# A change to a kernel

A Trainium2 kernel in raw Bass. Each change is traced through the code before it is run; then its result is given, and at the end why.

## The inputs

From the reference program:

~~~python
kernel_name = 'mk_flamingo_gated_d1_seqx_r8_77eb4d'
~~~

The reference program's inputs, by name, type and shape:

~~~text
x: float32 [8, 256, 128]
ctx_1024: float32 [8, 256, 128]
g_xattn: float32 [1]
g_ffn: float32 [1]
L0_xattn_Wq: float32 [128, 128]
L0_xattn_bq: float32 [128]
L0_xattn_Wk: float32 [128, 128]
L0_xattn_bk: float32 [128]
L0_xattn_Wv: float32 [128, 128]
L0_xattn_bv: float32 [128]
L0_xattn_Wo: float32 [128, 128]
L0_xattn_bo: float32 [128]
L0_ffn_Wqkv: float32 [6, 128, 3072]
L0_ffn_q_scale: float32 [6, 64]
L0_ffn_k_scale: float32 [6, 64]
L0_ffn_Wo: float32 [6, 1024, 128]
L0_ffn_ln_g: float32 [6, 128]
L0_ffn_ln_b: float32 [6, 128]
L0_ffn_W1: float32 [6, 128, 682]
L0_ffn_b1: float32 [6, 682]
L0_ffn_W2: float32 [6, 341, 128]
L0_ffn_b2: float32 [6, 128]
~~~

## The kernel

This version passes the check below. Parts that the changes do not touch are left out, as marked.

~~~python
from contextlib import ExitStack
import numpy as np
import concourse.bass as bass
from concourse import mybir
F32 = mybir.dt.float32
BF16 = mybir.dt.bfloat16
ALU = mybir.AluOpType
ACT = mybir.ActivationFunctionType
AX = mybir.AxisListType
P = 128
B, T = 8, 256
NT = T // P
# ... lines 13 to 19 left out
WIN = 32
# ... lines 21 to 24 left out
CH = 4
CW = 512
MASKED = -1.0e30
FREE = 1
EPS = 1e-5
BIG = 32 * 1024
def shape_constants():
# ... lines 32 to 37 left out
    scale = (base[None, :] ** ((t - T // 2) / f(WIN // 2))[:, None]).astype(f)
    cos, sin = np.cos(fr).T, np.sin(fr).T
    scale = scale.T
    sign = np.concatenate([-sin, sin])
    both = lambda a: np.concatenate([a, a])
    cq, sq = both(cos * scale), sign * both(scale)
    ck, sk = both(cos / scale), sign / both(scale)
# ... lines 45 to 72 left out
    c128 = np.concatenate([np.eye(P, dtype=f), np.full((P, P), 1.0 / P, f),
                           np.eye(P) - np.full((P, P), 1.0 / P, f), np.full((P, 1), EPS), flat(sumsel),
                           flat(xones), hmask, parts, mask_c, id32], 1).astype(f)
    return {"c_rot": flat(rot), "c_sel": np.ascontiguousarray(c128), "c_rsel": flat(rsel), "c_onehot": flat(onehot)}
C_PARTS = [("ident", P), ("mean", P), ("center", P), ("eps", 1), ("sumsel", 4 * 32), ("xones", 128), ("hmask", 4), ("parts", 2), ("mask_c", 2 * P), ("id32", WIN)]
def gated_flamingo(nc, x, ctx_in, xw, xvec, wn, wo, w1, w2, vec, c_rot, c_sel, c_rsel, c_onehot, out):
    with ExitStack() as st:
        def sb(name, shape, dt=F32):
            return st.enter_context(nc.sbuf_tensor(name, shape, dt))
        def sem(name):
            return st.enter_context(nc.semaphore(name))
        width = sum(w for _, w in C_PARTS)
        sel = sb("sel", [P, width])
        part, at = {}, 0
        for name, w in C_PARTS:
            part[name] = sel[:, at:at + w]
            at += w
        ident, mean_w, hmask = part["ident"], part["mean"], part["hmask"]
        sumsel = part["sumsel"].rearrange("p (j m) -> p j m", j=4)
        xones = part["xones"].rearrange("p (j m) -> p j m", j=4)
# ... lines 93 to 98 left out
        x1 = sb("x1", [P, B, T])
        xs = sb("xs", [P, B, T + 1])
# ... lines 101 to 103 left out
        big = sb("big", [P, BIG])
        used = [0]
        def view(cols, *shape, dt=F32):
            a = big[:, used[0]:used[0] + cols]
            used[0] += cols
            if dt == BF16:
                a = a.bitcast(BF16)
            names = "abcd"[:len(shape)]
            return a.rearrange(f"p ({' '.join(names)}) -> p {' '.join(names)}", **dict(zip(names, shape)))
        xtok = view(2 * P, NT, P)
        ctok = view(2 * P, NT, P)
        xhat = view(2 * P, NT, P)
        bst = sb("bst", [P, NT, 6])
        bag = sb("bag", [P, NT, 2])
        tv = sb("tv", [P, 5, NT])
        xhT = view(T, 1, T)[:, 0, :]
        cT = view(T, 1, T)[:, 0, :]
        qT = view(T, 1, T)[:, 0, :]
        kT = view(T, 1, T)[:, 0, :]
        kS = view(T, 1, T)[:, 0, :]
        vS = view(T, 1, T)[:, 0, :]
        kTb = view(T // 2, 1, T, dt=BF16)[:, 0, :]
        qpad = view(4 * T, 4, T)
        qpadb = view(4 * T // 2, 4, T, dt=BF16)
        vpad = view(NT * H * 32, NT, H, 32)
        xP = view(8 * 2 * T, 8, 2, T)
        xrd = view(T, 1, T)[:, 0, :]
        xo = view(T, 1, T)[:, 0, :]
        xo2 = view(T, 1, T)[:, 0, :]
        xproj = view(T, 1, T)[:, 0, :]
        stage_sel = view(UNITS * P, UNITS, P)
# ... lines 135 to 145 stand in the diff
        sT = one()
        sq = view(8 * T, 8, T)
        qs = view(UNITS * T, UNITS, T)
        rot = view(UNITS * T, UNITS, T)
        hat = view(UNITS * T, UNITS, T)
        pr_ = view(2 * 2 * 512, 2, 8, 2 * KW)
        pts = view(4 * 512, 4, 512)
        v2 = view(4 * 2 * 512, 4, 2, 512)
        dn2, dn4 = view(512 * 2, 2, 16, 32), view(256 * 2, 2, 16, 16)
        on = view(2 * 2 * 512, 2, 8, 2 * D)
        osb = view(PAIRS * T, PAIRS, T)
        n_s, n_y, n_t, n_r, n_z = one(), one(), one(), one(), one()
        half = lambda: view(T // 2, 1, T, dt=BF16)[:, 0, :]
        n_hi, n_mid, n_parts = half(), half(), half()
        s2, xc, sq2, y0, y1, xn = one(), one(), one(), one(), one(), one()
        gt = view(3 * T, 3, T)
        assert used[0] <= BIG
        used[0] = 0
        otok = view(B * 2 * P, B, 2, P)
# ... lines 165 to 176 left out
        w2_sb = sb("w2_sb", [P, 3, P])
        ps = st.enter_context(nc.psum_tensor("ps", [P, 8, 512], F32))
        s_first, s_const, s_w, s_wv, s_wo, s_wf, s_x = (
            sem(n) for n in ("s_first", "s_const", "s_w", "s_wv", "s_wo", "s_wf", "s_x"))
        s_out = [sem("s_out0"), sem("s_out1")]
        cast, gate, zero = sem("cast"), sem("gate"), sem("zero")
        xst, xln, xhat_d, xtr, xev, xpr, xqk, xvp, xpad, xpadb, xs_d, xmax = (
            sem(n) for n in ("xst", "xln", "xhat_d", "xtr", "xev", "xpr", "xqk", "xvp", "xpad", "xpadb", "xs_d", "xmax"))
        xv_d, xkb, xkt, xchain = sem("xv_d"), sem("xkb"), sem("xkt"), sem("xchain")
        x_go, x_pool = sem("x_go"), sem("x_pool")
        xmt, xmr, xsc, xex, xav, xrd_d, xo_d, xwo, xres = (
            sem(n) for n in ("xmt", "xmr", "xsc", "xex", "xav", "xrd_d", "xo_d", "xwo", "xres"))
        turned = sem("turned")
        rot_d, pool_go, added = sem("rot_d"), sem("pool_go"), [sem(f"added{g}") for g in range(4)]
        vcur, tabs, shifted, proj, sq_d, vp, vev, veven, radd, sums, ss_d, ln_d, y_d, r_d, rb, hat_d = (
            sem(n) for n in ("vcur", "tabs", "shifted", "proj", "sq_d", "vp", "vev", "veven", "radd", "sums", "ss_d", "ln_d",
                             "y_d", "r_d", "rb", "hat_d"))
        sc_d, max_d, sub_d, ex_d, den_d, rinv_d, pt_d, ptev, ov_d, on_d, ot_d, oev, wo_d, x_d, w_go, s_go, vf_free, y2_d, den_h, den_s = (
# ... lines 195 to 202 stand in the diff
        gx, tr_o, ev_o = sem("gx"), sem("tr_o"), sem("ev_o")
        xv_q, xv_k, xv_v, xv_o, g_x, g_f = (xv[:, i:i + 1] for i in range(6))
        CASTS = 4
        x_tok = x.rearrange("(b n p) d -> b p n d", b=B, p=P)
        c_tok = ctx_in.rearrange("(b n p) d -> b p n d", b=B, p=P)
        o_tok = out.rearrange("(b n p) d -> b p n d", b=B, p=P)
        hd = [4 * (i % 4) + i // 4 for i in range(H)]
        ORDER = [*range(0, 4), *range(8, 12), *range(4, 8), *range(12, 16)]
        HATS = [i // 2 + PAIRS // 2 * (i % 2) for i in range(PAIRS)]
        PE_PLAN = [(x_[0], int(x_[1:])) for x_ in """
            S0 F1 k0 k1 S1 k2 F2 T0 k3 T1 k4 g1 W0 W1 k5 T2 k6 T3 F4 k7 U0 U1 g3 W2 W3 V0 V1 V2 V3 U2 O0 O1 F5
            R0 O2 O3 R1 R2 U3 O4 R3 R4 O5 F6 R5 O6 R6 O7 F7 R7""".split()]
        ACT_PLAN = [(x_[0], int(x_[1:])) for x_ in """
            s0 s1 x0 F1 s2 F2 s3 t0 t1 s4 x1 F3 s5 t2 s6 t3 s7 u0 n0 v0 v1 F4 v2 u1 v3 u2 F5 u3""".split()]
        DVE_PLAN = [(x_[0], int(x_[1:])) for x_ in """
            X0 X1 D0 D1 c0 d0 c1 X2 d1 D2 c2 d2 X3 f0 D3 f1 c3 f2 d3 c4 f3 d4 Z0 c5 d5 Y0 c6 d6 n0 c7 Z1 d7 Y1
            N1 N2 N3 N4 N5 N6 H0 F5 H1 H2 H3 H4 F6 H5 e0 H6 F7 H7""".split()]
        POOL_PLAN = [(x_[0], int(x_[1:])) for x_ in """
            A0 F0 Z0 m0 Z1 m1 m2 m3""".split()]
        def share(plan, A, Bh, F, a_kinds, b_kinds, f_kinds):
            return [x_ for x_ in plan if x_[0] in a_kinds * A + b_kinds * Bh + f_kinds * F]
# ... lines 224 to 232 left out
        def pipeline(eng, body, layer_start=None, layer_second=None, outputs=None):
# ... lines 234 to 264 left out
        def _(eng):
# ... lines 266 to 274 left out
            with eng.Fori(1, B) as b:
                eng.wait_ge(xtr, b * 6 + FREE)
# ... lines 277 to 300 left out
            with eng.Fori(1, L) as l:
# ... lines 302 to 304 left out
                eng.wait_ge(vp, l * (B * 4) + FREE)
                load_values(l)
                eng.wait_ge(wo_d, l * B + FREE)
                eng.dma_start(wo_sb[:, :, :], wo[bass.ds(l, 1)].rearrange("a p j n -> p (a j) n")).then_inc(s_wo, 16)
                swaps(eng.snap(l * B))
                eng.wait_ge(fo, l * B + FREE)
# ... lines 311 to 321 left out
        def _(eng):
            eng.sem_inc(den_d, FREE)
            eng.memset(vpad, 0.0).then_inc(zero, 1)
            eng.memset(mcol[:, :, :], 0.0).then_inc(zero, 1)
            eng.memset(xs[:, :, 0:1], 0.0).then_inc(zero, 1)
            eng.memset(zeros[:, :, :], 0.0).then_inc(zero, 1)
            eng.wait_ge(s_first, 16 * 3)
            eng.wait_ge(s_const, 16 * 4)
            eng.tensor_copy(onehot[:, :, :], stage_hot).then_inc(cast, 1)
            eng.tensor_copy(id32[:, :], part["id32"]).then_inc(cast, 1)
            eng.tensor_copy(mask_cb[:, :, :].rearrange("p a k -> p (a k)"), part["mask_c"]).then_inc(cast, 1)
            eng.tensor_copy(rselb[:, :, :], stage_sel).then_inc(cast, 1)
            eng.wait_ge(zero, 4)
            def cross_body(b, X1, X2, X3):
                if X2:
                    eng.wait_ge(xv_d, b)
                    if X3:
                        eng.wait_ge(xav, b * 4 - 4)
                    eng.sem_inc(x_pool, 1)
                    vsrc = vS.rearrange("p (n a j d) -> p n a j d", n=NT, a=4, j=4)
                    vdst = vpad.rearrange("p n (a j) (m d) -> p n a j m d", j=4, m=4)
                    for n in range(NT):
# ... lines 344 to 355 stand in the diff
                        return eng.tensor_tensor(dst, src, zeros[rows, :, :], ALU.add)
                    return eng.tensor_copy(dst, src)
                for kind, i in share(POOL_PLAN, A, Bh, F, "Am", "Z", "F"):
                    if kind == "A":
                        if not first:
                            eng.wait_ge(fx, it + (1 - B) + FREE)
                        eng.wait_ge(vp, it * 4 + FREE)
                        if Bh:
                            eng.wait_ge(den_d, it * 2 - 2 + FREE)
                        for rows, off in ((slice(0, 64), 1), (slice(64, P), 0)):
                            copy(sT[rows, :].rearrange("p (a t) -> p a t", a=1), xs[rows, seq(b, 0), off:off + T], rows).then_inc(shifted, 1)
                    if kind == "F":
                        eng.wait_ge(fmean, it - 2 + FREE)
                        eng.wait_ge(x_d, it - 1 + FREE)
                        if not A:
                            eng.wait_ge(den_d, it * 2 - 2 + FREE)
                        for rows, off in ((slice(0, 64), 1), (slice(64, P), 0)):
                            copy(s2[rows, :].rearrange("p (a t) -> p a t", a=1), xs[rows, seq(b, 2), off:off + T], rows).then_inc(fsh, 1)
                    if kind == "Z":
# ... lines 375 to 377 left out
                        if F:
                            eng.wait_ge(fsh, it * 2 - 2)
                        w = pr_[:, i, :, :].rearrange("p g (r k) -> p (g r) k", r=2)
                        eng.tensor_tensor(dn2[:, i, :, :], w[:, :, 0:WIN], w[:, :, WIN:KW], ALU.add).then_inc(den_h, 1)
                        eng.wait_ge(den_h, it * 2 + (i - 1))
                        eng.tensor_tensor(dn4[:, i, :, :], dn2[:, i, :, 0:WIN // 2], dn2[:, i, :, WIN // 2:WIN], ALU.add).then_inc(den_d, 1)
                    if kind == "m":
                        src, at = qs[:, 4 * i:4 * i + 4, :], ORDER[4 * i]
                        eng.wait_ge(rot_d, it * PAIRS + (2 * i + 2))
                        eng.sem_inc(pool_go, 1)
                        for r in range(4):
                            to = 32 * (r ^ 1)
                            eng.dma_start(rot[to:to + 32, at:at + 4, :], src[32 * r:32 * r + 32], accum_op=ALU.add).then_inc(added[i], 16)
            pipeline(eng, body)
        @block.scalar
        def _(eng):
            eng.sem_inc(xmr, FREE)
            eng.wait_ge(s_first, 16 * 3)
# ... lines 396 to 402 stand in the diff
                        if n >= 8:
                            eng.wait_ge(xav, b * 4 + ((n - 8) // 4 + 1 - 4))
                        eng.activation(xP[:, n % 8, :, :], ps[:, 2 + n % 4, :].rearrange("p (a t) -> p a t", a=2),
                                       ACT.Exp).then_inc(xex, 1)
                if X1:
                    x1b = x1[:, b, :] if isinstance(b, int) else x1[:, bass.ds(b, 1), :].rearrange("p a t -> p (a t)")
                    eng.wait_ge(xtr, b * 6 + (2 + FREE))
                    eng.activation(x1b, ps[:, 0, 0:T], ACT.Copy).then_inc(xev, 1)
                    eng.wait_ge(xtr, b * 6 + (4 + FREE))
# ... lines 412 to 417 stand in the diff
                    eng.wait_ge(xln, b * 2 + 1)
# ... lines 419 to 424 stand in the diff
                def masked(j):
                    if X1:
                        eng.activation(qpad[:, j, :], qT, ACT.Copy, scale=hmask[:, j:j + 1]).then_inc(xpad, 1)
                if X2:
                    exps(4, 6)
                if X1:
                    eng.wait_ge(xqk, b * 2 + 2)
# ... lines 432 to 446 stand in the diff
                if X2:
                    exps(14, 16)
                if X1:
                    eng.wait_ge(xmt, b + 1)
# ... lines 451 to 465 stand in the diff
                        two = slice(2 * (i % 4), 2 * (i % 4) + 2)
                        eng.wait_ge(proj, it * PAIRS + (i + 1))
                        if i >= 4:
                            eng.wait_ge(sums, it * 2 + 1)
                        eng.activation(sq[:, two, :], ps[:, i % 2, :].rearrange("p (a t) -> p a t", a=2), ACT.Square).then_inc(sq_d, 1)
                    if kind == "n":
                        eng.wait_ge(ss_d, it + 1)
                        eng.activation(n_t, n_s, ACT.Ln).then_inc(ln_d, 1)
                        eng.wait_ge(ln_d, it + 1)
                        eng.activation(n_y, n_t, ACT.Exp, scale=-0.5).then_inc(y_d, 1)
                        eng.wait_ge(y_d, it + 1)
                        eng.activation(n_t, n_y, ACT.Square).then_inc(y2_d, 1)
                    if kind == "v":
                        eng.wait_ge(vp, it * 4 + (i + 1 + FREE))
                        if Bh:
                            eng.wait_ge(ov_d, it * 4)
                        eng.activation(v2[:, i, 1, :], ps[:, i % 2, :], ACT.Copy).then_inc(vev, 1)
                    if kind == "x":
                        eng.wait_ge(sub_d, it * 4 + (2 * i + 2 - 4))
                        chunk = pr_[:, i, :, :]
                        eng.activation(chunk, chunk, ACT.Exp).then_inc(ex_d, 1)
# ... lines 487 to 493 left out
                    if kind == "F" and i == 1:
                        eng.wait_ge(fmean, it - 1 + FREE)
                        eng.activation(sq2, ps[:, 3, 0:T], ACT.Square).then_inc(fsq, 1)
                    if kind == "F" and i == 2:
                        eng.wait_ge(fvar, it - 1)
                        eng.activation(y1, ps[:, 3, T:2 * T], ACT.Ln, bias=part["eps"]).then_inc(fln, 1)
                        eng.wait_ge(fln, it - 1)
                        eng.activation(y0, y1, ACT.Exp, scale=-0.5).then_inc(fy, 1)
                    if kind == "F" and i == 3:
                        eng.wait_ge(fxc, it - 1)
                        eng.activation(xn, xc, ACT.Identity, bias=vf[:, 5:6], scale=vf[:, 4:5]).then_inc(fxn, 1)
                    if kind == "F" and i == 4:
                        eng.wait_ge(fh, it * 3 - 5)
                        for j in range(2):
                            eng.activation(gt[:, j, :], ps[:, 3, j * T:j * T + T], ACT.Gelu, bias=vf[:, 9 + j:10 + j]).then_inc(fg, 1)
                    if kind == "F" and i == 5:
                        m = HC[2][1]
                        eng.wait_ge(fh, it * 3 - 4)
                        eng.activation(gt[0:m, 2, :], ps[0:m, 3, 0:T], ACT.Gelu, bias=vf[0:m, 11:12]).then_inc(fg, 1)
                        eng.preload_act_table_set("natural_log_exp_and_others")
            def outputs(first, last):
                for b in range(first, last):
                    eng.wait_ge(tr_o, b + 1)
                    eng.activation(otok[:, b, :, :], ps[:, b % 2, 0:T].rearrange("p (n d) -> p n d", n=NT),
                                   ACT.Copy).then_inc(ev_o, 1)
            pipeline(eng, body, outputs=outputs)
        @block.vector
        def _(eng):
            for s in (xres, on_d, fx, x_d):
# ... lines 523 to 528 stand in the diff
                    for n in range(NT):
                        eng.bn_stats(bst[:, n, :], xtok[:, n, :]).then_inc(chain, 1)
                    PER = 11
                    base = lambda c: b * PER + c
                    eng.wait_ge(chain, base(2))
                    eng.tensor_tensor(tv[:, 1, :], bst[:, :, 1], bst[:, :, 4], ALU.subtract).then_inc(chain, 1)
                    eng.tensor_tensor(tv[:, 2, :], bst[:, :, 2], bst[:, :, 5], ALU.add).then_inc(chain, 1)
                    eng.tensor_tensor(bag[:, 1, :], bst[:, :, 1], bst[:, :, 4], ALU.add).then_inc(chain, 1)
                    eng.wait_ge(chain, base(5))
                    eng.scalar_tensor_tensor(tv[:, 1, :], tv[:, 1, :], 0.25, tv[:, 1, :], ALU.mult, ALU.mult).then_inc(chain, 1)
                    eng.tensor_scalar(tv[:, 2, :], tv[:, 2, :], 1.0 / P, EPS, ALU.mult, ALU.add).then_inc(chain, 1)
                    eng.tensor_scalar(bag[:, 0, :], bag[:, 1, :], 0.5, None, ALU.mult).then_inc(chain, 1)
                    eng.wait_ge(chain, base(8))
                    eng.tensor_tensor(tv[:, 0, :], tv[:, 1, :], tv[:, 2, :], ALU.add).then_inc(xst, 1)
                if X3:
                    eng.wait_ge(xav, b * 4 - 4)
                    eng.reciprocal(xrd, ps[:, 7, 0:T]).then_inc(xrd_d, 1)
                    eng.wait_ge(xrd_d, b - 1)
                    eng.tensor_tensor(xo, ps[:, 6, 0:T], xrd, ALU.mult).then_inc(xchain, 1)
                    eng.wait_ge(xchain, b * 2 - 3)
                    eng.tensor_scalar(xo2, xo, xv_v, None, ALU.add).then_inc(xo_d, 1)
                if X1:
                    eng.wait_ge(xln, b * 2 + 2)
                    eng.tensor_tensor(tv[:, 3, :], tv[:, 2, :], tv[:, 2, :], ALU.mult).then_inc(chain, 1)
                    eng.wait_ge(chain, base(9))
                    eng.scalar_tensor_tensor(tv[:, 3, :], tv[:, 3, :], -0.5, tv[:, 0, :], ALU.mult, ALU.mult).then_inc(chain, 1)
                    eng.wait_ge(chain, base(10))
                    eng.scalar_tensor_tensor(tv[:, 4, :], tv[:, 3, :], 1.5, tv[:, 2, :], ALU.add, ALU.mult).then_inc(chain, 1)
                    eng.wait_ge(chain, base(11))
                    for n in range(NT):
                        eng.tensor_scalar(xhat[:, n, :], xtok[:, n, :], bag[:, 0, n:n + 1], tv[:, 4, n:n + 1],
                                          ALU.subtract, ALU.mult).then_inc(xhat_d, 1)
                if X3:
                    eng.wait_ge(xwo, b - 1)
                    eng.wait_ge(gate, 1)
                    eng.tensor_scalar(xproj, ps[:, 7, 0:T], xv_o, gates[:, 0:1], ALU.add, ALU.mult).then_inc(xchain, 1)
# ... lines 565 to 570 stand in the diff
                                      ALU.add, ALU.mult).then_inc(xqk, 1)
                    eng.tensor_scalar(kS, ps[:, 1, T:2 * T], xv_k, None, ALU.add).then_inc(xqk, 1)
                    eng.wait_ge(xpr, b * 4 + 4)
                    if X2:
                        eng.wait_ge(xvp, b * 8)
                    eng.tensor_copy(vS, ps[:, 0, 0:T]).then_inc(xv_d, 1)
                    eng.wait_ge(xqk, b * 2 + 1)
                    for j in range(4):
                        eng.tensor_scalar(qpadb[:, j, :], qT, hmask[:, j:j + 1], None, ALU.mult).then_inc(xpadb, 1)
                    for n in range(NT * PAIRS):
                        t_, pr = divmod(n, PAIRS)
                        eng.wait_ge(xs_d, b * (NT * PAIRS) + (n + 1))
                        at = 32 * (pr % 4) + 2 * (pr // 4)
                        eng.tensor_reduce(mcol[:, t_, at:at + 2], ps[:, n % 2, :].rearrange("p (a t) -> p a t", a=2),
# ... lines 585 to 610 stand in the diff
                    eng.wait_ge(rot_d, l * (B * PAIRS))
                eng.tensor_copy(va_c[:, :], src).then_inc(vcur, 1)
                eng.wait_ge(vcur, l + 1)
                for i in range(4):
                    eng.tensor_scalar(tab[:, i, :], rot_base[:, i, :], va_c[:, i:i + 1], None, ALU.mult).then_inc(tabs, 1)
            def layer_second(l, first):
                src = vecs[:, 0, :] if first else vecs[:, bass.ds(l, 1), :].rearrange("p a n -> p (a n)")
                if not first:
                    eng.wait_ge(fx, l * B + FREE)
                    eng.sem_inc(vf_free, 1)
                eng.tensor_copy(vf[:, :], src).then_inc(fvc, 1)
            def body(b, it, l, A, Bh, F, first):
                def norm_ffn(s):
                    if s == 0:
                        eng.wait_ge(fy, it - 1)
                        eng.scalar_tensor_tensor(y1, y0, -0.5, y0, ALU.mult, ALU.mult).then_inc(fchain, 1)
                        return
                    eng.wait_ge(fchain, it * 3 + (s - 6))
                    if s == 1:
                        eng.scalar_tensor_tensor(y1, ps[:, 3, T:2 * T], EPS, y1, ALU.add, ALU.mult).then_inc(fchain, 1)
                    if s == 2:
                        eng.scalar_tensor_tensor(y1, y1, 1.5, y0, ALU.add, ALU.mult).then_inc(fchain, 1)
                    if s == 3:
                        eng.tensor_tensor(xc, ps[:, 3, 0:T], y1, ALU.mult).then_inc(fxc, 1)
                def norm_heads(s):
                    if s == 6:
                        eng.wait_ge(nmid, it + 1)
                        eng.scalar_tensor_tensor(n_parts, n_mid, part["parts"][:, 1:2], n_z, ALU.mult, ALU.add).then_inc(r_d, 1)
                        return
                    if s == 1:
                        eng.wait_ge(y2_d, it + 1)
                        eng.scalar_tensor_tensor(n_t, n_t, -0.5, n_s, ALU.mult, ALU.mult).then_inc(nchain, 1)
                        return
                    eng.wait_ge(nchain, it * 4 + (s - 1))
                    if s == 2:
                        eng.scalar_tensor_tensor(n_r, n_t, 1.5, n_y, ALU.add, ALU.mult).then_inc(nchain, 1)
                    if s == 3:
                        eng.tensor_copy(n_hi, n_r).then_inc(nchain, 1)
                    if s == 4:
                        eng.scalar_tensor_tensor(n_z, n_hi, part["parts"][:, 0:1], n_r, ALU.mult, ALU.add).then_inc(nchain, 1)
                    if s == 5:
                        eng.tensor_copy(n_mid, n_z).then_inc(nmid, 1)
                def ffn(s):
                    f3 = it * 3 - 6
                    if s == 5:
                        m = HC[2][1]
                        eng.wait_ge(fh, f3 + 2)
                        eng.wait_ge(fg, it * 3 - 3)
                        eng.scalar_tensor_tensor(gt[0:m, 2, :], ps[0:m, 3, T:2 * T], vf[0:m, 8:9], gt[0:m, 2, :], ALU.add,
                                                 ALU.mult).then_inc(fu, 1)
                    if s == 6:
                        eng.wait_ge(fh, f3 + 3)
                        for j in range(2):
                            eng.scalar_tensor_tensor(gt[:, j, :], ps[:, 3, j * T:j * T + T], vf[:, 6 + j:7 + j],
                                                     gt[:, j, :], ALU.add, ALU.mult).then_inc(fu, 1)
                    if s == 7:
                        eng.wait_ge(fo, it - 1 + FREE)
                        xb = xs[:, seq(b, 2), 1:T + 1]
                        eng.scalar_tensor_tensor(xb, ps[:, 3:4, 0:T], vf[:, 12:13], xb, ALU.add, ALU.add).then_inc(fx, 1)
                if A:
                    eng.wait_ge(tabs, l * 4 + 4)
                if F:
                    eng.wait_ge(fvc, l if isinstance(b, int) else l + 1)
                for kind, i in share(DVE_PLAN, A, Bh, F, "cdnNH", "XDZYe", "Ff"):
# ... lines 675 to 680 stand in the diff
                        ffn(i)
                    if kind == "f":
                        norm_ffn(i)
                    if kind in "cd":
                        k = ORDER[2 * i] // PAIRS
                        bank = ps[:, i % 2, :].rearrange("p (a t) -> p a t", a=2)
                        eng.wait_ge(sq_d, it * PAIRS + (i + 1))
                    if kind == "c":
                        eng.tensor_tensor(rot[:, ORDER[2 * i]:ORDER[2 * i] + 2, :], bank,
                                          tab[:, 2 * k:2 * k + 1, :].to_broadcast((P, 2, T)), ALU.mult)
                    if kind == "d":
                        eng.tensor_tensor(qs[:, 2 * i:2 * i + 2, :], bank,
                                          tab[:, 2 * k + 1:2 * k + 2, :].to_broadcast((P, 2, T)), ALU.mult).then_inc(rot_d, 1)
                    if kind == "H":
                        two = slice(2 * HATS[i], 2 * HATS[i] + 2)
                        eng.wait_ge(rb, it * PAIRS + (i + 1))
                        eng.wait_ge(added[ORDER.index(two.start) // 4], it * 64 + 64)
                        if Bh and i % 4 == 0:
                            eng.wait_ge(sc_d, it * 2 + (i // 4 - 1))
                        eng.tensor_tensor(hat[:, two, :], rot[:, two, :], ps[:, i % 2, :].rearrange("p (a t) -> p a t", a=2),
                                          ALU.mult).then_inc(hat_d, 1)
# ... lines 702 to 706 left out
                    if kind == "D":
                        c, r = divmod(i, 2)
                        eng.wait_ge(max_d, it * 4 + (i + 1 - 4))
                        eng.tensor_tensor(pr_[:, c, :, KW * r:KW * r + KW], ps[:, 5 + r, :].rearrange("p (g k) -> p g k", g=8),
                                          top[:, c, r, :].rearrange("p (g k) -> p g k", k=1).to_broadcast((P, 8, KW)),
                                          ALU.subtract).then_inc(sub_d, 1)
                    if kind == "Z":
                        eng.wait_ge(den_d, it * 2 + (i - 1 + FREE))
                        eng.tensor_reduce(den[:, i, :], dn4[:, i, :, :], AX.X, ALU.add).then_inc(den_s, 1)
                        eng.wait_ge(den_s, it * 2 + (i - 1))
                        eng.reciprocal(rinv[:, i, :], den[:, i, :]).then_inc(rinv_d, 1)
                    if kind == "Y":
                        eng.wait_ge(ov_d, it * 4 + (2 * i + 2 - 4))
                        eng.wait_ge(rinv_d, it * 2 + (i - 1))
                        for r in range(2):
                            scale = rinv[:, i, :].rearrange("p (g r) -> p g r", r=2)[:, :, r:r + 1]
                            eng.tensor_tensor(on[:, i, :, D * r:D * r + D], ps[:, 5 + r, :].rearrange("p (g d) -> p g d", g=8),
                                              scale.to_broadcast((P, 8, D)), ALU.mult).then_inc(on_d, 1)
                    if kind == "e":
                        eng.wait_ge(wo_d, it + FREE)
                        xb = xs[:, seq(b, 1), 1:T + 1]
                        eng.tensor_tensor(xb, xb, ps[:, 2:3, T:2 * T], ALU.add).then_inc(x_d, 1)
            def outputs(first, last):
                eng.wait_ge(fx, L * B - B + last + FREE)
                for b in range(first, last):
                    eng.scalar_tensor_tensor(x1[:, b, :], xs[:, b, 1:T + 1], gates[:, 1:2], x1[:, b, :], ALU.mult,
                                             ALU.add).then_inc(gx, 1)
            pipeline(eng, body, layer_start, layer_second, outputs)
        @block.tensor
        def _(eng):
# ... lines 737 to 742 stand in the diff
                    for n in range(NT):
                        eng.transpose(ps[:, 0, n * P:n * P + P], xtok[:, n, :], ident).then_inc(xtr, 1)
                    eng.wait_ge(xmr, b + FREE)
                    for n in range(NT):
                        eng.transpose(ps[:, 1, n * P:n * P + P], ctok[:, n, :], ident).then_inc(xtr, 1)
                def normed_tokens():
                    eng.wait_ge(xev, b * 3 + 1)
                    for n in range(NT):
                        eng.wait_ge(xhat_d, b * NT + (n + 1))
                        eng.transpose(ps[:, 0, n * P:n * P + P], xhat[:, n, :], ident).then_inc(xtr, 1)
                def projections():
                    eng.wait_ge(xev, b * 3 + 3)
                    eng.matmul(ps[:, 1, 0:T], xw_sb[:, 0, :], xhT, start=True, stop=True).then_inc(xpr, 1)
                    eng.matmul(ps[:, 1, T:2 * T], xw_sb[:, 1, :], cT, start=True, stop=True).then_inc(xpr, 1)
                    for n in range(NT):
                        eng.matmul(ps[:, 0, n * P:n * P + P], cT[:, n * P:n * P + P], xw_sb[:, 2, :],
                                   start=True, stop=True).then_inc(xpr, 1)
                def row_scores(first, last):
# ... lines 761 to 775 left out
                def scores(s):
                    if s == 0:
                        eng.wait_ge(cast, 1)
                        eng.wait_ge(xkt, b)
                        eng.wait_ge(xmr, b + FREE)
# ... lines 781 to 792 left out
                        rows = slice(32 * (i % 4), 32 * (i % 4) + 32)
                        eng.matmul(ps[:, 2 + i % 4, :].rearrange("p (a t) -> p a t", a=2), onehot[rows, i // 4, :],
                                   mrow[rows, :].rearrange("p (a t) -> p a t", a=1).to_broadcast((32, NT, T)),
                                   start=False, stop=True, skip_group_check=True).then_inc(xsc, 1)
                def weigh(q, bank):
                    if q == 0 and bank == 6:
                        eng.wait_ge(xvp, b * 8)
                    if q == 0 and bank == 7:
                        eng.wait_ge(xres, b - 1 + FREE)
                    eng.wait_ge(xex, b * H + (4 * q + 4 - H))
                    for kt in range(NT):
                        for i in range(4 * q, 4 * q + 4):
                            h = hd[i]
                            g = h // 4
                            w = vpad[:, kt, h, :] if bank == 6 else xones[:, h % 4, :]
                            mm = eng.matmul(ps[32 * g:32 * g + 32, bank, 0:T], w, xP[:, i % 8, kt, :],
                                            start=q == 0 and kt == 0, stop=q == 3 and kt == 1, skip_group_check=True)
                    if bank == 7:
# ... lines 811 to 824 stand in the diff
                    projections()
                if X2:
                    weigh(0, 6)
                    weigh(0, 7)
                    scores(3)
                between = ((scores, 4), (weigh, 1, 6), (weigh, 1, 7), (scores, 5), (scores, 6), (weigh, 2, 6), (weigh, 2, 7), (scores, 7))
                for n, (step, *which) in enumerate(between):
                    if X1:
# ... lines 833 to 838 stand in the diff
                    eng.wait_ge(xmax, b * (NT * PAIRS) + NT * PAIRS)
                    for n in range(NT):
                        mm = eng.transpose(ps[:, 1, n * P:n * P + P], mcol[:, n, :], ident)
                    mm.then_inc(xmt, 1)
                if X2:
# ... lines 844 to 856 stand in the diff
                        eng.wait_ge(shifted, it * 2 + 2)
                        eng.wait_ge(s_w, layer_of(eng, it, 0) * 16 + 16)
                    if k < 2 and Bh:
                        eng.wait_ge(hat_d, it * PAIRS + (k - 1))
                    if k >= 2:
                        eng.wait_ge(rot_d, it * PAIRS + (k - 1))
                    for a in range(2):
                        u = ORDER[2 * k + a]
                        mm = eng.matmul(ps[:, k % 2, a * T:a * T + T], wn_sb[:, u * P:u * P + P], sT, start=True, stop=True)
                    mm.then_inc(proj, 1)
                def head_sums(g):
                    eng.wait_ge(sq_d, it * PAIRS + (2 * g + 2))
                    if g == 1 and Bh:
                        eng.wait_ge(ss_d, it)
                        eng.wait_ge(x_d, it - 1 + FREE)
                    for n in range(4 * g - 4, 4 * g + 4):
                        u = ORDER[n]
                        q = u % 4
# ... lines 875 to 899 left out
                def score(c):
                    if c == 0:
                        eng.wait_ge(on_d, it * 4 + (FREE - 4))
# ... lines 903 to 913 left out
                    for g in range(8):
                        p, t = 4 * c + g // 2, g % 2
                        for w in range(4):
                            for r in range(2):
                                rows, at = slice(64 * r, 64 * r + 64), P * t + WIN * w
                                skip = WIN if at == 0 else 0
                                mm = eng.matmul(ps[WIN * w:WIN * w + WIN, 5 + r, KW * g + skip:KW * g + KW],
                                                hat[rows, p, at:at + WIN], hat[rows, PAIRS + p, at - WIN + skip:at + WIN],
# ... lines 922 to 933 left out
                def weigh(q):
# ... lines 935 to 939 left out
                    if q == 2:
                        eng.wait_ge(on_d, it * 4 + (2 + FREE - 4))
# ... lines 942 to 951 left out
                def turn_outputs(q):
                    if q % 2 == 0:
                        eng.wait_ge(on_d, it * 4 + (q + 2 + FREE - 4))
# ... lines 955 to 961 left out
                def ffn(s):
                    def up(col, j, at, stop=True):
                        o, m = HC[j]
                        o += HID * (col == "gate")
                        return eng.matmul(ps[0:m, 3, at:at + T], w1_sb[:, o:o + m], xn, start=True, stop=True)
                    if s == 1:
                        eng.wait_ge(fsh, it * 2 - 2)
                        eng.wait_ge(fx, it - 2 + FREE)
                        eng.matmul(ps[:, 3, 0:T], part["center"], s2, start=True, stop=True).then_inc(fmean, 1)
                    if s == 2:
                        eng.wait_ge(fsq, it - 1)
                        eng.matmul(ps[:, 3, T:2 * T], mean_w, sq2, start=True, stop=True).then_inc(fvar, 1)
# ... lines 974 to 986 left out
                    if s == 7:
                        for j, (_, m) in enumerate(HC):
# ... lines 989 to 991 left out
                def project_out(p):
                    if p == 0:
                        eng.wait_ge(s_wo, layer_of(eng, it, 1) * 16 + 16)
                        eng.wait_ge(x_d, it - 1 + FREE)
# ... lines 996 to 1003 left out
                for kind, i in share(PE_PLAN, A, Bh, F, "kgRV", "STWUO", "F"):
                    steps[kind](i)
            def outputs(first, last):
                for b in range(first, last):
# ... lines 1008 to 1010 left out
                    for n in range(NT):
                        mm = eng.transpose(ps[:, b % 2, n * P:n * P + P], x1[:, b, n * P:n * P + P], ident)
# ... lines 1013 to 1053 left out
~~~

## The check

Each version is built for the chip and then run in the instruction-level simulator with its race detector on. The run must end, and the outputs must be finite and agree with the reference within bounds. A version can fail by a data race, a semaphore race, a deadlock, NaN or inf, wrong values, a read of memory that it has not written, or a refusal by the build. The simulator fills memory that was never written with NaN and refuses most reads of bytes that still belong to an earlier tile.

## Change 1, to the kernel above

~~~diff
--- before.py
+++ after.py
@@ -135,11 +135,8 @@
         stage_hot = view(4 * P, 4, P)
         assert used[0] <= BIG
         used[0] = 0
-        xc0 = view(CH * CW, CH, CW)
-        sq0 = view(CH * CW, CH, CW)
-        va0 = view(CH * CW, CH, CW)
-        z0 = view(CH * CW, CH, CW)
-        z1 = view(CH * CW, CH, CW)
+        used[0] = 24576
+        sq0, z0, z1 = view(CH * CW, CH, CW), view(CH * CW, CH, CW), view(CH * CW, CH, CW)
         assert used[0] <= BIG
         used[0] = 0
         one = lambda: view(T, 1, T)[:, 0, :]
@@ -195,8 +192,9 @@
             sem(n) for n in ("sc_d", "max_d", "sub_d", "ex_d", "den_d", "rinv_d", "pt_d", "ptev", "ov_d", "on_d", "ot_d", "oev",
                              "wo_d", "x_d", "w_go", "s_go", "vf_free", "y2_d", "den_h", "den_s"))
         chain, nchain, nmid = sem("chain"), sem("nchain"), sem("nmid")
-        nmean, nxc, nsq, nvar, nva, nln, ny, nxn, nt = (
-            sem(n) for n in ("nmean", "nxc", "nsq", "nvar", "nva", "nln", "ny", "nxn", "nt"))
+        LN_BANKS = [(0, 1), (0, 1), (0, 1), (4, 5)]
+        nmean, nsq, nvar, nln, ny, nxn, nt = (
+            sem(n) for n in ("nmean", "nsq", "nvar", "nln", "ny", "nxn", "nt"))
         fsh, fmean, fsq, fvar, fln, fy, fchain, fxc, fxn = (
             sem(n) for n in ("fsh", "fmean", "fsq", "fvar", "fln", "fy", "fchain", "fxc", "fxn"))
         fh, fg, fu, fo, fx, fvc = (sem(n) for n in ("fh", "fg", "fu", "fo", "fx", "fvc"))
@@ -344,12 +342,13 @@
                         for j in range(4):
                             eng.tensor_copy(vdst[:, n, :, j, j, :], vsrc[:, n, :, j, :]).then_inc(xvp, 1)
             cross(eng, cross_body)
-            eng.wait_ge(nxn, CH)
             eng.memset(gt[:, 2, :], 0.0).then_inc(zero, 1)
             for r in range(2):
                 eng.wait_ge(zero, 5 + r)
                 eng.memset(v2[64 * r:64 * r + 32, 0, 0, :], 0.0).then_inc(zero, 1)
             eng.wait_ge(zero, 7)
+            eng.wait_ge(xres, B + FREE)
+            eng.wait_ge(nxn, CH - 1)
             def body(b, it, l, A, Bh, F, first):
                 def copy(dst, src, rows):
                     if isinstance(b, int):
@@ -396,7 +395,16 @@
             eng.activation(gates[:, :], xv[:, 4:6], ACT.Tanh).then_inc(gate, 1)
             eng.preload_act_table_set("natural_log_exp_and_others")
             eng.wait_ge(zero, 4)
+            def norm_squares(c):
+                eng.wait_ge(nmean, c + 1)
+                eng.activation(sq0[:, c, :], ps[:, LN_BANKS[c][0], :], ACT.Square).then_inc(nsq, 1)
+            def norm_roots(c):
+                eng.wait_ge(nvar, c + 1)
+                eng.activation(z0[:, c, :], ps[:, LN_BANKS[c][1], :], ACT.Ln, bias=part["eps"]).then_inc(nln, 1)
+                eng.wait_ge(nln, c + 1)
+                eng.activation(z0[:, c, :], z0[:, c, :], ACT.Exp, scale=-0.5).then_inc(ny, 1)
             def cross_body(b, X1, X2, X3):
+                late = X2 and not X1
                 def exps(first, last):
                     for n in range(first, last):
                         eng.wait_ge(xsc, b * H + (n + 1 - H))
@@ -412,6 +420,8 @@
                     eng.activation(cT, ps[:, 1, 0:T], ACT.Copy).then_inc(xev, 1)
                 if X2:
                     exps(0, 2)
+                if late:
+                    norm_squares(0)
                 if X1:
                     eng.wait_ge(xst, b + 1)
                     eng.activation(tv[:, 1, :], tv[:, 0, :], ACT.Ln).then_inc(xln, 1)
@@ -419,6 +429,8 @@
                     eng.activation(tv[:, 2, :], tv[:, 1, :], ACT.Exp, scale=-0.5).then_inc(xln, 1)
                 if X2:
                     exps(2, 4)
+                if late:
+                    norm_roots(0)
                 if X1:
                     eng.wait_ge(xtr, b * 6 + (6 + FREE))
                     eng.activation(xhT, ps[:, 0, 0:T], ACT.Copy).then_inc(xev, 1)
@@ -432,15 +444,24 @@
                     eng.activation(kTb, kS, ACT.Copy).then_inc(xkb, 1)
                 if X2:
                     exps(6, 8)
+                if late:
+                    norm_squares(1)
                 masked(0)
                 if X2:
                     exps(8, 10)
+                if late:
+                    norm_roots(1)
                 masked(1)
                 if X2:
                     exps(10, 12)
+                if late:
+                    norm_squares(2)
                 masked(2)
                 if X2:
                     exps(12, 14)
+                if late:
+                    norm_roots(2)
+                if X2:
                     eng.wait_ge(xsc, b * H)
                 if X1:
                     eng.activation(kT, kS, ACT.Copy).then_inc(xkt, 1)
@@ -451,15 +472,8 @@
                     eng.activation(mrow[:, 0:T], ps[:, 1, 0:T], ACT.Copy).then_inc(xmr, 1)
                 masked(3)
             cross(eng, cross_body)
-            for c in range(CH):
-                eng.wait_ge(nxc, c + 1)
-                eng.activation(sq0[:, c, :], xc0[:, c, :], ACT.Square).then_inc(nsq, 1)
-            for c in range(CH):
-                eng.wait_ge(nva, c + 1)
-                eng.activation(z0[:, c, :], va0[:, c, :], ACT.Ln).then_inc(nln, 1)
-            for c in range(CH):
-                eng.wait_ge(nln, c + 1)
-                eng.activation(z0[:, c, :], z0[:, c, :], ACT.Exp, scale=-0.5).then_inc(ny, 1)
+            norm_squares(CH - 1)
+            norm_roots(CH - 1)
             def body(b, it, l, A, Bh, F, first):
                 for kind, i in share(ACT_PLAN, A, Bh, F, "snv", "xtu", "F"):
                     if kind == "s":
@@ -523,6 +537,16 @@
                 eng.sem_inc(s, FREE)
             eng.wait_ge(s_first, 16 * 3)
             eng.wait_ge(zero, 4)
+            def norm_rows(c):
+                eng.wait_ge(ny, c + 1)
+                eng.scalar_tensor_tensor(z1[:, c, :], z0[:, c, :], -0.5, z0[:, c, :], ALU.mult, ALU.mult).then_inc(nt, 1)
+                eng.wait_ge(nt, 3 * c + 1)
+                eng.scalar_tensor_tensor(z1[:, c, :], ps[:, LN_BANKS[c][1], :], EPS, z1[:, c, :], ALU.add, ALU.mult).then_inc(nt, 1)
+                eng.wait_ge(nt, 3 * c + 2)
+                eng.scalar_tensor_tensor(z1[:, c, :], z1[:, c, :], 1.5, z0[:, c, :], ALU.add, ALU.mult).then_inc(nt, 1)
+                eng.wait_ge(nt, 3 * c + 3)
+                eng.tensor_tensor(xs[:, 2 * c:2 * c + 2, 1:T + 1], ps[:, LN_BANKS[c][0], :].rearrange("p (a t) -> p a t", a=2),
+                                  z1[:, c, :].rearrange("p (a t) -> p a t", a=2), ALU.mult).then_inc(nxn, 1)
             def cross_body(b, X1, X2, X3):
                 if X1:
                     eng.wait_ge(s_x, b * 32 + 32)
@@ -565,6 +589,9 @@
                     eng.wait_ge(xchain, b * 2 - 2)
                     x1b = x1[:, b - 2, :] if isinstance(b, int) else x1[:, bass.ds(b - 2, 1), :].rearrange("p a t -> p (a t)")
                     eng.tensor_tensor(x1b, x1b, xproj, ALU.add).then_inc(xres, 1)
+                if X2 and not X1:
+                    for c in range(CH - 1):
+                        norm_rows(c)
                 if X1:
                     eng.wait_ge(xpr, b * 4 + 2)
                     eng.tensor_scalar(qT, ps[:, 1, 0:T], xv_q, float(np.float32(1) / np.sqrt(np.float32(XD))),
@@ -585,26 +612,6 @@
                                           AX.X, ALU.max, negate=True).then_inc(xmax, 1)
             cross(eng, cross_body)
             eng.wait_ge(s_const, 16 * 4)
-            for c in range(CH):
-                eng.wait_ge(nmean, c + 1)
-                eng.tensor_tensor(xc0[:, c, :], x1[:, 2 * c:2 * c + 2, :].rearrange("p a t -> p (a t)"), ps[:, c, :],
-                                  ALU.subtract).then_inc(nxc, 1)
-            for c in range(CH):
-                eng.wait_ge(nvar, c + 1)
-                eng.tensor_scalar(va0[:, c, :], ps[:, 4 + c, :], EPS, None, ALU.add).then_inc(nva, 1)
-            for c in range(CH):
-                eng.wait_ge(ny, c + 1)
-                eng.tensor_tensor(z1[:, c, :], z0[:, c, :], z0[:, c, :], ALU.mult).then_inc(nt, 1)
-            for c in range(CH):
-                eng.wait_ge(nt, c + 1)
-                eng.scalar_tensor_tensor(z1[:, c, :], z1[:, c, :], -0.5, va0[:, c, :], ALU.mult, ALU.mult).then_inc(nt, 1)
-            for c in range(CH):
-                eng.wait_ge(nt, CH + c + 1)
-                eng.scalar_tensor_tensor(z1[:, c, :], z1[:, c, :], 1.5, z0[:, c, :], ALU.add, ALU.mult).then_inc(nt, 1)
-            for c in range(CH):
-                eng.wait_ge(nt, 2 * CH + c + 1)
-                eng.tensor_tensor(xs[:, 2 * c:2 * c + 2, 1:T + 1], xc0[:, c, :].rearrange("p (a t) -> p a t", a=2),
-                                  z1[:, c, :].rearrange("p (a t) -> p a t", a=2), ALU.mult).then_inc(nxn, 1)
             def layer_start(l, first):
                 src = vecs[:, 0, 0:4] if first else vecs[:, bass.ds(l, 1), 0:4].rearrange("p a n -> p (a n)")
                 if not first:
@@ -675,6 +682,8 @@
                     if kind == "n":
                         eng.wait_ge(sums, it * 2 + 2)
                         eng.tensor_scalar(n_s, ps[:, 2, 0:T], 1e-24, 65536.0, ALU.max, ALU.mult).then_inc(ss_d, 1)
+                        if not Bh:
+                            norm_rows(CH - 1)
                     if kind == "N":
                         norm_heads(i)
                     if kind == "F":
@@ -737,6 +746,15 @@
             for s in (xtr, vp, wo_d, fo, fmean):
                 eng.sem_inc(s, FREE)
             eng.wait_ge(s_first, 16 * 3)
+            def center(c):
+                eng.wait_ge(xres, 2 * c + 2 + FREE)
+                if 0 < c < CH - 1:
+                    eng.wait_ge(nxn, c)
+                eng.matmul(ps[:, LN_BANKS[c][0], :], part["center"], x1[:, 2 * c:2 * c + 2, :].rearrange("p a t -> p (a t)"),
+                           start=True, stop=True).then_inc(nmean, 1)
+            def variance(c):
+                eng.wait_ge(nsq, c + 1)
+                eng.matmul(ps[:, LN_BANKS[c][1], :], mean_w, sq0[:, c, :], start=True, stop=True).then_inc(nvar, 1)
             def cross_body(b, X1, X2, X3):
                 def tokens():
                     eng.wait_ge(s_x, b * 32 + 32)
@@ -811,14 +829,20 @@
                         mm.then_inc(xav, 1)
                 if X1:
                     tokens()
+                late = X2 and not X1
                 if X2:
                     scores(0)
+                if late:
+                    center(0)
+                if X2:
                     scores(1)
                 if X3:
                     eng.wait_ge(xo_d, b - 1)
                     eng.matmul(ps[:, 7, 0:T], xw_sb[:, 3, :], xo2, start=True, stop=True).then_inc(xwo, 1)
                 if X1:
                     normed_tokens()
+                if late:
+                    variance(0)
                 if X2:
                     scores(2)
                 if X1:
@@ -833,6 +857,10 @@
                         row_scores(2 * n, 2 * n + 2)
                     if X2:
                         step(*which)
+                    if late:
+                        for at, do, c in ((0, center, 1), (2, variance, 1), (4, center, 2), (6, variance, 2)):
+                            if at == n:
+                                do(c)
                 if X2:
                     weigh(3, 6)
                 if X1:
@@ -844,13 +872,9 @@
                     weigh(3, 7)
             cross(eng, cross_body)
             eng.wait_ge(xres, B + FREE)
-            for c in range(CH):
-                eng.matmul(ps[:, c, :], mean_w, x1[:, 2 * c:2 * c + 2, :].rearrange("p a t -> p (a t)"),
-                           start=True, stop=True).then_inc(nmean, 1)
-            for c in range(CH):
-                eng.wait_ge(nsq, c + 1)
-                eng.matmul(ps[:, 4 + c, :], mean_w, sq0[:, c, :], start=True, stop=True).then_inc(nvar, 1)
-            eng.wait_ge(nxn, CH)
+            center(CH - 1)
+            variance(CH - 1)
+            eng.wait_ge(nxn, CH - 1)
             def body(it, A, Bh, F):
                 def project(k):
                     if k == 0:
~~~

### Trace

1. Hunks in order.
- Scratch: `xc0`, `va0` go; `sq0`, `z0`, `z1` (2048 columns each) now start at column 24576 of `big`.
- Semaphores: `nxc`, `nva` removed, `LN_BANKS` added.
- Pool: wait `nxn >= CH` becomes `xres >= B + FREE` and `nxn >= CH - 1`, after the memsets.
- ACT: `norm_squares`, `norm_roots` for c 0..2 inside the cross pass with `late = X2 and not X1`; c = 3 after it.
- DVE: `norm_rows` for c 0..2 in the late pass, c = 3 inside body kind "n" when `not Bh`; old loops removed.
- PE: `center`, `variance` on banks 0/1 for c 0..2 late, banks 4/5 for c = 3 after cross; then `nxn >= CH - 1`.

2. Which pass is late? X1 works on batch b, X2 on b-1, X3 on b-2 (`x1[:, b - 2, :]`, `xex >= b*H + ... - H`). X2 without X1 is b = 8 only. `center(0..2)` need `xres >= 3, 5, 7`, batches up to 5, which X3 finished by b = 7. `center(3)` needs 9, met by batch 7 in pass b = 9. Covered.

3. Are banks 0 and 1 free at b = 8? PE runs `scores(0)` first, which waits `xmr >= b + FREE` = 9, so ACT's read of bank 1 into `mrow` in pass 7 is complete. Bank 0's last readers are the DVE max reductions; PE passed `xmax` before the `mcol` transposes of pass 7. Free.

4. Bank reuse for c = 1: `center(1)` waits `nxn >= 1`, incremented by the last DVE read of bank 0, after its read of bank 1. ACT's reads precede `ny`. `center(2)` waits `nxn >= 2`. Banks 4/5 for c = 3: PE's `weigh(3, ·)` waited for all 16 `xex`, so ACT has finished with them. Ordered.

5. Deadlock at b = 8? PE: scores0, center0, scores1, the `xwo` matmul, variance0, scores2, weigh0, scores3, scores4, center1, weigh1, variance1, scores5, scores6, center2, weigh2, variance2, scores7. ACT: exps 0-1, squares0, exps 2-3, roots0, exps 4-7, squares1, exps 8-9, roots1, exps 10-11, squares2, exps 12-13, roots2.
- DVE reaches `norm_rows(0)` after `xwo >= 7`, issued before variance0. `center(1)` needs only `norm_rows(0)`, hence `roots(0)`, which needs variance0: earlier on PE.
- `roots(1)` needs variance1, after weigh1, which needs exps 4-7: earlier on ACT. `squares(2)` needs center2, which needs `norm_rows(1)`, fed by `roots(1)`: earlier on ACT. `roots(2)` needs weigh2, hence exps 8-11: earlier.
No cycle among the printed waits.

6. Cross-phase space: `xtok`..`xhat` 768, six T views to 2304, `kTb` 2432, `qpad` 3456, `qpadb` 3968, `vpad` 4992, `xP` 9088, four T views 10112, `stage_sel` 2048 (UNITS = 16) to 12160, `stage_hot` 12672. The LN buffers at 24576 do not meet these.

7. Body space, which LN chunk 3 outlives the start of: `sT` 256; `sq` 2304; `qs` 6400; `rot` 10496; `hat` 14592; `pr_` 16640; `pts` 18688; `v2` 22784; `dn2` 23808; `dn4` 24320; `on` 26368; `osb` (8*256) 28416; `n_s` 28416..28672; `n_y` to 28928; `n_t` 29184; `n_r` 29440; `n_z` 29696; three halves to 30080; `s2` 30336; `xc` 30592; `sq2` 30848. The end, with `gt`, is 32384, under 32768. UNITS = 16 follows from `m0..m3` taking 4 units each and from `hat[rows, PAIRS + p]` with p up to 7; a larger value such as 24 would break the assert.

8. LN buffers: `sq0` 24576..26624, `z0` 26624..28672, `z1` 28672..30720. Chunk 3 lies at `sq0` 26112..26624, `z0` 28160..28672, `z1` 30208..30720. Thus `n_s` is exactly the second half of `z0[:, 3, :]`.

9. Is `z0[:, 3, :]` still needed when `n_s` is written? In body at it = 0 (A only, Bh false) DVE does:
`eng.tensor_scalar(n_s, ps[:, 2, 0:T], 1e-24, 65536.0, ...).then_inc(ss_d, 1)` and directly after it `norm_rows(CH - 1)`.
`norm_rows(3)` waits `ny >= 4`, an ACT count already reached: ACT ran `norm_roots(3)` before its first body square, and `sums` depends on those squares. It then issues `scalar_tensor_tensor(z1[:, 3, :], z0[:, 3, :], -0.5, z0[:, 3, :], ...)`. That reads 28160..28672, the last 256 columns of which the preceding DVE instruction writes.

10. Does anything order the `n_s` write with that read? Nothing waits on `ss_d` on DVE between them. The Trainium skill (VectorE, the DRAIN section) states that the drain between DVE operations does not make a same-engine read-after-write safe without a semaphore; the kernel itself waits between dependent DVE pairs (`xrd_d`, `chain`, `nt`). So the write and the read of 28416..28672 are unordered. If they happened in program order, batch 7's reciprocal roots would be replaced by scaled sums of squares; either way the overlap is a fault.

11. Other uses of the overlap at it = 0. ACT's "n" writes `n_t` and `n_y` at 28672..29184, which is `z1[:, 0, :]`, last read before `nxn` reached 1, hence long done. `n_r`, `n_z` and the halves fall in `z1` chunks 1 and 2, finished too. `s2`, `xc`, `sq2` belong to F passes, later than it = 0. `on` and `osb` are Bh work, later than it = 0 and after `norm_rows(3)`. Only `n_s` collides.

12. Other readers of `xs`: Pool's first A copy takes batch 0 and waits `nxn >= 3`, which covers batches 0..5; batches 6 and 7 are written in it = 0's DVE body, ahead of the later DVE counts Pool needs. Banks 4/5 are next used by Bh steps at it = 1, which need `hat` from DVE after `norm_rows(3)`. Sound.

13. Legality: each DVE operation in `norm_rows` has one PSUM input and the other in SBUF; the Trainium skill (PSUM) allows that. The matmuls write 512 fp32, one bank. Sound.

14. Ranking. The cross-phase handshake holds up. The fault met first, on every schedule, is the DVE write of `n_s` followed without a wait by the DVE read of `z0[:, 3, :]` over the same 256 columns. A race detector should report it there, before any output comparison; if same-engine pairs were taken as ordered, wrong values for batch 7 would follow. The forecast is a data race.

Verdict before the run: it fails with a data race (chance of passing: 6 in 100).

### Result

The version failed with a data race.

~~~text
RaceCondition: Single-core race (core 0)
READ(big) without proper synchronization with prior op WRITE(big) which is DVE instruction #368, but this READ is only synchronized with DVE instructions through #365.
Prior Instruction I-2054 : DVE TensorScalarPtr wait:S[sums]>=2 out=[dt.float32@big_set+28416:[[32768, 128], [1, 256]]] in=[dt.float32@ps_set+1024:[[4096, 128], [1, 256]], 0.000000000000000000000001, 65536] op0=AluOpType.max reverse0=False op1=AluOpType.mult reverse1=False apply_transpose=False is_tensor_scalar_addr=False is_scalar_tensor_tensor=False is_tensor_tensor_scan=False negate_second_output=False  update:S[ss_d]++1
Current Instruction I-2056 : DVE TensorScalarPtr wait:S[ny]>=4 out=[dt.float32@big_set+30208:[[32768, 128], [1, 512]]] in=[dt.float32@big_set+28160:[[32768, 128], [1, 512]], -0.5, dt.float32@big_set+28160:[[32768, 128], [1, 512]]] op0=AluOpType.mult reverse0=False op1=AluOpType.mult reverse1=False apply_transpose=False is_tensor_scalar_addr=False is_scalar_tensor_tensor=True is_tensor_tensor_scan=False negate_second_output=False  update:S[nt]++1
~~~

## Trying a fix

Steps 8 to 10 found this fault. DVE's `TensorScalarPtr` writes `n_s` at `big_set+28416`; the next DVE read, `z0[:, 3, :]` at `big_set+28160` for 512 columns, covers it and waits only for `ny`. The chunk must stay intact, so `used[0] = 24576` must move, not gain a wait.

~~~diff
--- before.py
+++ after.py
@@ -136,5 +136,5 @@
         assert used[0] <= BIG
         used[0] = 0
-        used[0] = 24576
+        used[0] = 22272
         sq0, z0, z1 = view(CH * CW, CH, CW), view(CH * CW, CH, CW), view(CH * CW, CH, CW)
         assert used[0] <= BIG
~~~

The buffers become `sq0` 22272..24320, `z0` 24320..26368, `z1` 26368..28416, ending where `n_s` begins and starting above the cross pass's 12672. Chunk 3 then meets only `dn4`, `on` and `osb`, which wait for the Bh half. `sq0` chunk 0 meets `v2[:, 3, 1, :]`, but PE has read it before ACT's wait on `nvar`. The remaining risk lies in left-out lines or a fault that this race hid. Chance of passing: 86 in 100.

The patched version passed the check.

The run confirms that moving `used[0]` to 22272 is enough for the check; the patched version was not run on a chip. It cures the fault, adds no wait and gives up no part of the change. "Must move" is too strong: calling `norm_rows(CH - 1)` before the `n_s` write would also keep the roots intact until their last use, though no run tried it. No second place shows the slip.

## Why change 1 failed

The deciding rule comes from the message: a read must be synchronized with the prior write to the same bytes, also when one engine issues both. The Trainium skill (VectorE, DRAIN) agrees that program order alone is unsafe.

In the first passing kernel the five scratch buffers took columns 0 to 10240, clear of `n_s` at 28416. Where they met other body views, the chunks were finished first: every chunk's final multiply was issued before the layers, and PE waited `nxn >= CH` before its body.

A chip would be harmed too: even in perfect order the first write destroys half of chunk 3's roots, those of batch 7, before their use. Chip effect not run.

The trace in hindsight. One statement was false: step 13 says that each DVE operation in `norm_rows` has one PSUM input, but the first and third of its four operations take both tensor inputs from SBUF (`z0` with `z0`, and `z1` with `z0`); its conclusion stands, since none has more than one PSUM input. Steps 7 to 10 decided it. The message also settles the doubt in step 14 whether the checker orders two neighbouring DVE instructions: it does not. Step 7 inferred UNITS = 16 from the plans, as its definition is left out; the printed offset of `n_s` confirms the total.

The failing run stopped at this pair. The patched version keeps the handshake of steps 2 to 5 and the banks of step 12, and its pass shows no fault there in the simulator. Step 12 rests in part on left-out lines of the score and output steps.

To carry over. When a change moves scratch to a new offset and also defers its last use into a later phase, add up that phase's views and compare each live chunk with what the phase writes before the deferred read or unordered with it, including the instruction just before it on the same engine.
